# A change to a kernel

A Trainium2 kernel in raw Bass for eight cores. Each change is traced through the code before it is run; then its result is given, and at the end why.

## The inputs

From the reference program:

~~~python
kernel_name = 'mk_flamingo_gated_d1_seqx_r4_ea8c8d'
~~~

The reference program's inputs, by name, type and shape, before any split over the cores:

~~~text
x: float32 [8, 256, 1024]
ctx_4096: float32 [8, 256, 1024]
g_xattn: float32 [1]
g_ffn: float32 [1]
L0_ffn_rmsnorm_weight: float32 [1024]
L0_ffn_Wg: float32 [2752, 1024]
L0_ffn_Wu: float32 [2752, 1024]
L0_ffn_Wd: float32 [1024, 2752]
~~~

## The kernel

This version passes the check below. Parts that the changes do not touch are left out, as marked.

~~~python
import math
from contextlib import ExitStack
import concourse.bass as bass
from concourse import mybir
from concourse.alu_op_type import AluOpType as ALU
F32 = mybir.dt.float32
BF16 = mybir.dt.bfloat16
F16 = mybir.dt.float16
ACT = mybir.ActivationFunctionType
AX_X = mybir.AxisListType.X
AX_XY = mybir.AxisListType.XY
CORES = 8
P = 128
B, L, D, I = 8, 2 * P, 1024, 2752
HALF = D // 2
HEADS = HALF // P
NT = L // P
NK = D // P
NI = -(-I // P)
LAST = I - (NI - 1) * P
TOPK = int(2 * math.log(L))
MAGIC = 1.5 * 2.0 ** 23
HALF_MAGIC = 1536.0
LOW_MAGIC = MAGIC + 0x6600
QMAX = 127.0
TAKEN = -3.0e38
LN_EPS = 1e-5
RMS_EPS = 1e-6
assert 8 < TOPK < 16 and LAST == P // 2 and B == CORES
UNITS = NI + NK
WD_SLOTS = 3
SLOT_OF = [0, 1, 2, 3, 0, 1, 2, 3, 0, 1, 2, 3, 4, 5, 6, 7, 0, 1, 2, 3, 4, 5]
GU_SLOTS = 8
WD_ROOM = [0, 1, 2, 3, 4, 5, 6, 1]
WD_ROOMS = 7
WD_OVER = 8
WD_SPLIT = 14 * P
LAST_SPLIT = 7 * P
WT_SLOTS = 14
WDT_SLOTS = 6
WORK_BANKS = 4
T_SLOTS = 4
C_FWD = 0
C_FWDS = 2 * P
C_FWDU = 4 * P
C_INV = 6 * P
C_AGG = C_INV + 4 * P
C_SUM = C_AGG + 4 * P
C_IDENT = C_SUM + P
C_END = C_IDENT + P
T_FWD = 0
T_INV = 2 * P
T_IDENT = 6 * P
T_HELD = 7 * P
T_END = 9 * P
def dft_constants():
    import numpy as np
    t = np.arange(L, dtype=np.float64)[:, None]
    out = np.zeros((P, T_END), np.float64)
    for eo in range(2):
        f = (2 * np.arange(64) + eo)[None, :]
        re, im = np.cos(2 * np.pi * f * t / L), -np.sin(2 * np.pi * f * t / L)
        m = np.concatenate([re, im], axis=1)
        if eo == 0:
            m[:, 64] = np.cos(np.pi * t[:, 0])
        out[:, T_FWD + eo * P:T_FWD + (eo + 1) * P] = m[:P]
        out[P - 1, T_HELD + eo * P:T_HELD + (eo + 1) * P] = m[P - 1:].sum(axis=0)
        lag = np.arange(L)[None, :]
        c = 2 * np.cos(2 * np.pi * f.T * lag / L) / L
        s = 2 * np.sin(2 * np.pi * f.T * lag / L) / L
        inv_plain = np.concatenate([c, c], axis=0)
        inv_corr = np.concatenate([s, -s], axis=0)
        if eo == 0:
            inv_plain[0] = 1.0 / L
            inv_plain[64] = np.cos(np.pi * lag[0]) / L
            inv_corr[0] = 0.0
            inv_corr[64] = 0.0
        for kind, m in enumerate((inv_plain, inv_corr)):
            j = 2 * kind + eo
            out[:, T_INV + j * P:T_INV + (j + 1) * P] = m[:, :P]
    out[:, T_IDENT:T_IDENT + P] = np.eye(P)
    return out.astype(np.float32)
def rows(i):
    return P if i < NI - 1 else LAST
def tiles_of(u):
    if u < NI - 1:
        return [(0, NK), (NK, 2 * NK)]
    if u == NI - 1:
        return [(0, NK)]
    return [(a, min(a + NK, NI)) for a in range(0, NI, NK)]
Q_AFTER = 11
RMS_LOAD = 9
DOWN_LOAD = 20
TRANSPOSED = []
for _u in range(UNITS):
    if _u == Q_AFTER:
        TRANSPOSED += [("q", t) for t in range(NT)]
    TRANSPOSED += [(_u, n) for n in range(len(tiles_of(_u)))]
PAIRS = NK // 2
WEIGHTS_AT = (1, 4)
ABREAST = 2
POOL_ADDS = 2
ROWS_AT = 2
def _two(*names):
    return [name + (i,) for name in names for i in range(2)]
WORK = (_two(("k", 0), ("ks", 0), ("q", 0)) + [("corr", 0, 1), ("corr", 0, 0)]
        + _two(("k", 1), ("u", 0), ("q", 1), ("u", 1), ("wt", 0)) + [("wf", 0, i) for i in range(4)]
        + [("corr", 1, 1), ("corr", 1, 0)] + [("agg", 0, 0), ("agg", 0, 1)] + _two(("wt", 1),)
        + [("wf", 1, i) for i in range(4)] + [("agg", 1, 0), ("agg", 1, 1)] + [("s",), None]
        + [("gu", i) for i in range(NI)]
        + [("rows", 0), ("mx",), ("rb",)] + [("down", c) for c in range(ROWS_AT)]
        + [("rows", 1)] + [("down", c) for c in range(ROWS_AT, PAIRS)] + [("last",)])
def work_use(*name):
    at = WORK.index(name)
    return at % WORK_BANKS, sum(WORK[n] is not None for n in range(at % WORK_BANKS, at, WORK_BANKS))
def transposed_before(u, n):
    return TRANSPOSED.index((u, n))
SCALED = [18, 20, 22, 23, 24, 25, 26, 27, 28, 28, 28]
TRANSPOSED_BY = [14, 16, 18, 20, 21, 22, 23, 23, 23, 23, 24]
ROUNDED = [(0, 0, 4), (0, 4, 8), (0, 8, 14), (0, 14, NI), (1, 0, 12), (1, 12, NI)]
def split(u):
    return WD_SPLIT if u < UNITS - 1 else LAST_SPLIT
def rounded_before(u):
    return 2 * u if u < NI else 2 * NI - 1 + u - NI
def program(nc, io, out):
    ctx = ExitStack()
    with ctx:
        def sb(name, shape, dt=F32):
            return ctx.enter_context(nc.sbuf_tensor(name, shape, dt))
        def sem(name):
            return ctx.enter_context(nc.semaphore(name))
# ... lines 132 to 136 left out
        ident16 = sb("ident16", [P, P], F16)
        am = sb("am", [P, UNITS, 2])
        ws = sb("ws", [P, UNITS, 2])
        rw = sb("rw", [P, UNITS, 2])
        ram = sb("ram", [P, UNITS, 2])
        wsu_last = sb("wsu_last", [P, 1])
        gates = sb("gates", [P, 2])
# ... lines 144 to 150 left out
        Z = sb("Z", [P, HEADS])
# ... lines 152 to 157 left out
        REGION = 24 * D
        region = sb("region", [P, REGION])
        taken = [0]
        def part(n):
            taken[0] += n
            assert taken[0] <= REGION
            return region[:, taken[0] - n:taken[0]]
        def quarters(ap):
            return ap.rearrange("p (k e c) -> p k e c", k=2, e=2)
        def halves(ap):
            return ap.rearrange("p (e c) -> p e c", e=2)
        def heads(ap):
            return ap.rearrange("p (n l) -> p n l", n=HEADS)
        EXTRA_AT = (NI + 4) * L + NI * L // 2
        ck = part(2 * D).rearrange("p (t d) -> p t d", t=NT)
        KS_1, US_1, PT = (quarters(part(2 * D)) for _ in range(3))
        CR = heads(part(D))
# ... lines 175 to 178 left out
        R, W = (heads(part(D)) for _ in range(2))
        qf = halves(part(D))
        KS, US = [KS_0, KS_1], [US_0, US_1]
# ... lines 182 to 184 left out
        WT = halves(part(D))
        ODD = heads(part(HALF))
        taken[0] = 0
        GROUPS = [(0, 8), (8, 16), (16, 18)]
        hid = part((NI + 1 + len(GROUPS)) * L).rearrange("p (n l e) -> p n l e", l=L, e=2)
        q2_room = part(NI * L // 2)
        q2_pairs = q2_room.bitcast(BF16).rearrange("p (n l e) -> p n l e", l=L, e=2)
        wdT = part(WDT_SLOTS * NI * P // 2).bitcast(BF16).rearrange("p (s n d) -> p s n d", s=WDT_SLOTS, n=NI)
        more_raw = region[:, EXTRA_AT:EXTRA_AT + 4 * 2 * D]
        U_room = part(max(NT * D, I))
        U = U_room[:, 0:NT * D].rearrange("p (t d) -> p t d", t=NT)
        qT = part(NK * L // 2).bitcast(BF16).rearrange("p (k l) -> p k l", k=NK)
        gs = [part(2 * L).rearrange("p (i l) -> p i l", i=2) for _ in range(2)]
        mx, sbc = part(L), part(L)
        dg = part(L).rearrange("p (t k) -> p t k", t=NT)
        dg2 = part(L).rearrange("p (t k) -> p t k", t=NT)
        def hidden_unit(i):
            return hid[:, i // 2, :, i % 2]
        wsd_rows = const[:, 0:NK * P].rearrange("p (j d) -> p j d", j=NK)
        dgw = const[:, NK * P:2 * NK * P].rearrange("p (j d) -> p j d", j=NK)
        o = gs
        work = ctx.enter_context(nc.psum_tensor("work", [P, WORK_BANKS, 512], F32))
        slots = ctx.enter_context(nc.psum_tensor("slots", [P, T_SLOTS, NK, P], F16))
        fwd_in = sem("fwd_in")
        swapped_table_done = sem("swapped_table_done")
        held_table_copied = sem("held_table_copied")
        held_table_in = sem("held_table_in")
        agg_table_done = sem("agg_table_done")
        sum_table_zeroed = sem("sum_table_zeroed")
        const_in = sem("const_in")
        gate_in = sem("gate_in")
        rms_in = sem("rms_in")
        k_swapped = sem("k_swapped")
        u_swapped = [sem(f"u_swapped{h}") for h in range(2)]
        x_in = [[sem(f"x_in{t}_{c}") for c in range(2)] for t in range(NT)]
        ctx_in = [sem(f"ctx_in{h}") for h in range(2)]
        fold_done = [sem(f"fold_done{h}") for h in range(2)]
        gu_in = [sem(f"gu_in{n}") for n in range(GU_SLOTS)]
        wd_in = [sem(f"wd_in{n}") for n in range(WD_ROOMS)]
        wsu_in = sem("wsu_in")
        result_out = sem("result_out")
        bank_full = [sem(f"bank_full{n}") for n in range(WORK_BANKS)]
        bank_free = [sem(f"bank_free{n}") for n in range(WORK_BANKS)]
        slot_full, slot_free = sem("slot_full"), sem("slot_free")
        set_up = sem("set_up")
        gate_done = sem("gate_done")
        row_max_done = sem("row_max_done")
        row_scale_done = sem("row_scale_done")
        row_inverse_done = sem("row_inverse_done")
        max_inverse_done = sem("max_inverse_done")
        rounded_by_pool = sem("rounded_by_pool")
        rest_rounded = sem("rest_rounded")
        stats_done = sem("stats_done")
        mean_done = sem("mean_done")
        var_done = sem("var_done")
        rstd_done = sem("rstd_done")
        shift_done = sem("shift_done")
        queries_done = sem("queries_done")
        ident_done = sem("ident_done")
        products_done = sem("products_done")
        corr_done = sem("corr_done")
        top8_done = sem("top8_done")
        nmax_done = sem("nmax_done")
        taken8_done = sem("taken8_done")
        top16_done = sem("top16_done")
        pad_done = sem("pad_done")
        taken16_done = sem("taken16_done")
        exp_done = sem("exp_done")
        mask_done = sem("mask_done")
        inverse_sum_done = sem("inverse_sum_done")
        weights_done = sem("weights_done")
        key_prod_done = sem("key_prod_done")
        weighted_done = sem("weighted_done")
        held_prod_done = sem("held_prod_done")
        x1_done = sem("x1_done")
        stats2_done = sem("stats2_done")
        mean2_done = sem("mean2_done")
        var2_done = sem("var2_done")
        rstd2_done = sem("rstd2_done")
        centred_done = sem("centred_done")
        token_max_done = sem("token_max_done")
        rstd2_sq_done = sem("rstd2_sq_done")
        mean_sq_done = sem("mean_sq_done")
        mean_sq_eps_done = sem("mean_sq_eps_done")
        rms_root_done = sem("rms_root_done")
        norm_scale_done = sem("norm_scale_done")
# ... lines 271 to 285 left out
        hidden_scale_done = sem("hidden_scale_done")
        hidden_inverse_done = sem("hidden_inverse_done")
        out_scale_done = sem("out_scale_done")
        hidden_diag_done = sem("hidden_diag_done")
        hidden_scaled = sem("hidden_scaled")
        hidden_rounded = sem("hidden_rounded")
        row_diag_done = sem("row_diag_done")
        down_scaled = sem("down_scaled")
        out_done = sem("out_done")
        last_hidden_done = sem("last_hidden_done")
        ident = const[:, C_IDENT:C_END]
        def table(first, j):
            return const[:, first + j * P:first + (j + 1) * P]
        def agg_table(j):
            return table(C_INV, j) if j < 2 else table(C_AGG, j)
        def low(ap):
            return ap.bitcast(F16).rearrange("p (n two) -> p n two", two=2)[:, :, 0]
        def raw_gu(u):
            at, n = SLOT_OF[u] % 4 * 2 * D, 2 if u < NI - 1 else 1
            room = raw if SLOT_OF[u] < 4 else more_raw
            return room[:, at:at + n * D].rearrange("p (g d) -> p g d", g=n)
        wT_room = wT[:, WD_OVER:WT_SLOTS].rearrange("p s g k d -> p (s g k d)").bitcast(F32)
        def raw_wd(j):
            room = WD_ROOM[j]
            if room == 0:
                return q2_room[:, 0:I]
            if room == 1:
                return U_room[:, 0:I]
            if room > 4:
                at = (room - 5) * I
                return wT_room[:, at:at + I]
            at = (room - 2) * I
            return raw[:, at:at + I]
        def raw_range(u):
            if u < NI:
                at = SLOT_OF[u] * 2 * D
                return at, at + (2 * D if u < NI - 1 else D)
            at = (WD_ROOM[u - NI] - 2) * I
            return at, at + I
        def raw_before(u):
            a0, a1 = raw_range(u)
            if u == NI + 1:
                return TRANSPOSED.index(("q", NT - 1)) + 1
            if u < NI:
                over = [v for v in range(u) if SLOT_OF[v] == SLOT_OF[u]]
            elif 2 <= WD_ROOM[u - NI] <= 4:
                over = [v for v in range(NI) if SLOT_OF[v] < 4 and raw_range(v)[0] < a1 and a0 < raw_range(v)[1]]
            else:
                over = [v for v in range(NI, u) if WD_ROOM[v - NI] == WD_ROOM[u - NI]]
            return transposed_before(over[-1], len(tiles_of(over[-1])) - 1) + 1 if over else 0
        def loads_before(u):
            if u < NI:
                return sum(1 for v in range(u) if SLOT_OF[v] == SLOT_OF[u])
            return WD_ROOM[:u - NI].count(WD_ROOM[u - NI])
        def full(eng, *name):
            b, n = work_use(*name)
            eng.wait_ge(bank_full[b], n + 1)
            return work[:, b, :]
        def freed(*name):
            return bank_free[work_use(*name)[0]]
        def wait_emptied(eng, *name):
            b, n = work_use(*name)
            eng.wait_ge(bank_free[b], n + 1)
        x_d = io["x"].rearrange("(t p) d -> p t d", p=P)
        c_d = io["ctx"].rearrange("(t p) d -> p t d", p=P)
        wd_d = io["wd"].rearrange("(j p) i -> j p i", p=P)
        out_d = out.rearrange("(t p) d -> p t d", p=P)
        block = ctx.enter_context(nc.Block())
        @block.sync
        def _(sp):
            def load(u):
                if raw_before(u):
                    sp.wait_ge(slot_full, raw_before(u))
                if u < NI and SLOT_OF[u] >= 4 and not loads_before(u):
                    full(sp, "agg", 0, 1)
                if u < NI - 1:
                    sp.dma_start(raw_gu(u), io["wgu"][u]).then_inc(gu_in[SLOT_OF[u]], 16)
                elif u == NI - 1:
                    sp.dma_start(raw_gu(u)[:, 0, :], io["wgu_last"]).then_inc(gu_in[SLOT_OF[u]], 16)
                else:
                    j = u - NI
                    if WD_ROOM[j] == 0:
                        full(sp, "agg", 1, 1)
                    if WD_ROOM[j] > 4:
                        full(sp, "gu", WT_SLOTS - 1)
                    sp.dma_start(raw_wd(j), wd_d[j]).then_inc(wd_in[WD_ROOM[j]], 16)
            def swap_held(h):
                for i in range(2):
                    wait_emptied(sp, "u", h, i)
                last = ck[P - 1:P, 1, h * HALF:(h + 1) * HALF]
                for dst, src in ((US[h][64:P, 1], US[h][0:64, 0]), (US[h][1:64, 1], US[h][65:P, 0]),
                                 (US[h][0:1, 1, 1], US[h][64:65, 0, 1]),
                                 (US[h][0:1, 1, 0], last)):
                    sp.dma_start(dst, src).then_inc(u_swapped[h], 16)
            for h in range(2):
                c = slice(h * HALF, (h + 1) * HALF)
                sp.dma_start(ck[:, :, c], c_d[:, :, c]).then_inc(ctx_in[h], 16)
                if h == 0:
                    sp.dma_start(const[:, C_FWD:C_FWDS], io["const"][:, T_FWD:T_INV]).then_inc(fwd_in, 16)
                    for t in range(NT):
                        for half in range(2):
                            d = slice(half * HALF, (half + 1) * HALF)
                            sp.dma_start(xl[:, t, d], x_d[:, t, d]).then_inc(x_in[t][half], 16)
                    load(0)
                    load(1)
                    for at, first, end in ((C_IDENT, T_IDENT, T_HELD), (C_INV, T_INV, T_IDENT)):
                        sp.dma_start(const[:, at:at + end - first], io["const"][:, first:end]).then_inc(const_in, 16)
                    sp.wait_ge(held_table_copied, 1)
                    sp.dma_start(const[P - 1:P, C_FWDU:C_INV], io["const"][P - 1:P, T_HELD:T_END]).then_inc(held_table_in, 16)
            for n, name in enumerate(("g_x", "g_f")):
                sp.dma_start(gates[:, n:n + 1], io[name].partition_broadcast(P)).then_inc(gate_in, 16)
            for u in range(2, RMS_LOAD):
                load(u)
                if u == 4:
                    swap_held(0)
            swap_held(1)
            sp.wait_ge(u_swapped[1], 64)
            sp.dma_start(w_rms, io["w_rms"].partition_broadcast(P)).then_inc(rms_in, 16)
            for u in [*range(RMS_LOAD, DOWN_LOAD), NI, *range(DOWN_LOAD, NI), *range(NI + 1, UNITS)]:
                load(u)
                if u == NI + 3:
                    sp.wait_ge(row_scale_done, NI)
                    sp.dma_start(wsu_last[0:LAST, :], ws[LAST:P, NI - 1, 0:1]).then_inc(wsu_in, 16)
            tiles = [(j, 0, NT) for j in range(PAIRS - 1)] + [(PAIRS - 1, t, t + 1) for t in range(NT)]
            for n, (j, t0, t1) in enumerate(tiles):
                sp.wait_ge(out_done, n + 1)
                c = slice(j * 2 * P, (j + 1) * 2 * P)
                sp.dma_start(out_d[:, t0:t1, c], xl[:, t0:t1, c]).then_inc(result_out, 16)
            sp.wait_ge(result_out, 16 * len(tiles))
        @block.gpsimd
        def _(pool):
            done = [0]
            def weights(end):
                for u in range(done[0], end):
                    n = 2 if u < NI - 1 else 1
                    pool.wait_ge(max_inverse_done, u + 1)
                    pool.tensor_scalar(rw[:, u, 0:n], ram[:, u, 0:n], QMAX, 1.0e8, ALU.mult, ALU.min).then_inc(row_inverse_done, 1)
                    pool.tensor_scalar(ws[:, u, 0:n], am[:, u, 0:n], 1.0 / QMAX, 1e-8, ALU.mult, ALU.max).then_inc(row_scale_done, 1)
                    pool.wait_ge(row_inverse_done, u + 1)
                    if u < NI:
                        for g in range(2 if u < NI - 1 else 1):
                            pool.tensor_scalar(raw_gu(u)[:, g, :], raw_gu(u)[:, g, :], rw[:, u, g:g + 1], LOW_MAGIC,
                                               ALU.mult, ALU.add).then_inc(rounded_by_pool, 1)
                    else:
                        t = raw_wd(u - NI)[:, 0:split(u)]
                        pool.tensor_scalar(t, t, rw[:, u, 0:1], LOW_MAGIC, ALU.mult, ALU.add).then_inc(rounded_by_pool, 1)
                done[0] = max(end, done[0])
            def fold_second():
                c = slice(HALF, D)
                pool.wait_ge(ctx_in[1], 16)
                for dst, src, reader in ((kf, ck[:, :, c], "ks"), (qf, qn, "q")):
                    if reader == "q":
                        pool.wait_ge(queries_done, 4)
                    full(pool, reader, 0, 1)
                    pool.tensor_tensor(dst[:, 0, :], src[:, 0, :], src[:, 1, :], ALU.add).then_inc(fold_done[1], 1)
                    pool.tensor_tensor(dst[:, 1, :], src[:, 0, :], src[:, 1, :], ALU.subtract).then_inc(fold_done[1], 1)
            def products():
                full(pool, "corr", 0, 0)
                for i in range(2):
                    wait_emptied(pool, "q", 1, i)
                for n in range(2):
                    if n == 0:
                        for i in range(2):
                            wait_emptied(pool, "k", 1, i)
                    else:
                        pool.wait_ge(k_swapped, 32)
                    pool.tensor_tensor(PT[:, n], q_1, KS[1][:, n], ALU.mult).then_inc(products_done, 1)
            def key_products(h):
                for i in range(2):
                    wait_emptied(pool, "wf", h, i)
                for k in range(2):
                    pool.tensor_tensor(KS[h][:, k], KS[h][:, k], WS[h], ALU.mult).then_inc(key_prod_done, 1)
            def held_products(h):
                for k in range(2):
                    pool.wait_ge(weighted_done, 2 * h + k + 1)
                    pool.tensor_tensor(US[h][:, k], US[h][:, k], WS[h], ALU.mult).then_inc(held_prod_done, 1)
# ... lines 462 to 474 left out
            key_products(0)
            held_products(0)
            weights(8)
            key_products(1)
            held_products(1)
            weights(Q_AFTER)
            pool.wait_ge(var2_done, NT)
            pool.tensor_tensor(rstd2, veps2, minus_half[:, :], ALU.pow).then_inc(rstd2_done, 1)
            pool.wait_ge(x1_done, 4)
            pool.memset(hidden_unit(NI - 1), 0.0).then_inc(last_zeroed, 1)
            pool.wait_ge(mean_sq_eps_done, 1)
            pool.tensor_tensor(r2, ms2, minus_half[:, :], ALU.pow).then_inc(rms_root_done, 1)
            weights(Q_AFTER)
            for p in range(NI // 2 - 1):
                weights(SCALED[p - 1] if p else Q_AFTER + 5)
                for i in (2 * p, 2 * p + 1):
                    wait_emptied(pool, "gu", i)
                    pool.wait_ge(silu_done, i + 1)
                    pool.tensor_tensor(hidden_unit(i), hidden_unit(i), gs[p % 2][:, i % 2, :], ALU.mult).then_inc(hidden_done, 1)
            weights(SCALED[-1])
            weights(UNITS)
            for j in range(POOL_ADDS):
                pool.wait_ge(down_scaled, 2 * (j + 1))
                c = slice(j * 2 * P, (j + 1) * 2 * P)
                pool.tensor_tensor(xl[:, :, c], xl[:, :, c], o[j % 2][:, :, :], ALU.add).then_inc(out_done, 1)
        @block.scalar
        def _(act):
            done = [0]
            def empty_slot(at, out_ap, src):
                act.wait_ge(slot_full, at + 1)
                act.activation(out_ap, src, ACT.Copy, bias=-HALF_MAGIC).then_inc(slot_free, 1)
            def weights(end):
                for u in range(done[0], end):
                    if WT_SLOTS <= u < NI:
                        b, n = work_use("gu", u - WT_SLOTS)
                        act.wait_ge(bank_full[b], n + 1)
                    j = u - NI
                    if j >= WDT_SLOTS:
                        b, n = work_use("down", (j - WDT_SLOTS) // 2)
                        act.wait_ge(bank_full[b], n + 1)
                    for n, (b0, b1) in enumerate(tiles_of(u)):
                        at = transposed_before(u, n)
                        dst = wT[:, u % WT_SLOTS, n] if u < NI else wdT[:, j % WDT_SLOTS, b0:b1, :]
                        empty_slot(at, dst, slots[:, at % T_SLOTS, 0:b1 - b0, :])
                done[0] = max(end, done[0])
            rounded = [NI]
            def round_down(end):
                for u in range(rounded[0], end):
                    act.wait_ge(row_inverse_done, u + 1)
                    t = raw_wd(u - NI)[:, split(u):I]
                    act.activation(t, t, ACT.Copy, bias=LOW_MAGIC, scale=rw[:, u, 0:1]).then_inc(rest_rounded, 1)
                rounded[0] = max(end, rounded[0])
            def normalise_second():
                act.wait_ge(fold_done[0], 4)
                for t in range(NT):
                    act.activation(qn[:, t, :], xl[:, t, HALF:D], ACT.Identity,
                                   bias=nmr[:, t:t + 1], scale=rstd[:, t:t + 1]).then_inc(queries_done, 1)
            def empty(out_ap, *name):
                act.activation(out_ap, full(act, *name), ACT.Copy).then_inc(freed(*name), 1)
            def keys(h):
                for i in range(2):
                    empty(KS[h][:, 0, i, :], "k", h, i)
                if h == 0:
                    for i in range(2):
                        empty(KS[h][:, 1, i, :], "ks", h, i)
            def swap_keys():
                for i in range(2):
                    wait_emptied(act, "k", 1, i)
                for to in (0, 64):
                    act.dma_start(KS[1][to:to + 64, 1], KS[1][64 - to:P - to, 0]).then_inc(k_swapped, 16)
            def held(h):
                for i in range(2):
                    empty(US[h][:, 0, i, :], "u", h, i)
            def odd(h):
                if h == 1:
                    act.wait_ge(corr_done, 2)
                act.activation(ODD[:, :, :], heads(full(act, "corr", h, 1)), ACT.Copy).then_inc(freed("corr", h, 1), 1)
            def exponents(h):
                act.wait_ge(nmax_done, h + 1)
                if h == 1:
                    full(act, "wt", 0, 1)
                for n in range(HEADS):
                    act.activation(W[:, n, :], CR[:, n, :], ACT.Exp, bias=nmax[:, n:n + 1]).then_inc(exp_done, 1)
            def normalise_weights(h):
                act.wait_ge(inverse_sum_done, h + 1)
                for n in range(HEADS):
                    act.activation(W[:, n, :], W[:, n, :], ACT.Copy, scale=rz[:, n:n + 1]).then_inc(weights_done, 1)
            def weight_spectra(h, step):
                if step == 0:
                    if h == 1:
                        full(act, "wf", 0, 3)
                    for i in range(2):
                        empty(WT[:, i, :], "wt", h, i)
                else:
                    for i in range(2):
                        empty(WS[h][:, i, :], "wf", h, i)
# ... lines 571 to 573 left out
            for half in range(2):
                act.activation(swapped[:, :, half, :], forward[:, :, 1 - half, :], ACT.Copy).then_inc(swapped_table_done, 1)
            act.activation(const[:, C_FWDU:C_INV], const[:, C_FWD:C_FWDS], ACT.Copy).then_inc(held_table_copied, 1)
            keys(0)
            normalise_second()
            act.wait_ge(const_in, 32)
            act.activation(ident16[:, :], ident, ACT.Copy).then_inc(ident_done, 1)
            act.activation(const[:, C_AGG + 2 * P:C_SUM], const[:, C_INV + 2 * P:C_AGG], ACT.Copy,
                           scale=-1.0).then_inc(agg_table_done, 1)
            act.wait_ge(gate_in, 32)
# ... lines 584 to 607 left out
            for t in range(NT):
                act.activation(U[:, t, :], U[:, t, :], ACT.Copy, bias=LOW_MAGIC, scale=sc[:, t:t + 1]).then_inc(tokens_rounded, 1)
            act.wait_ge(token_scale_done, 1)
            for t in range(NT):
                act.activation(dg[:, t, :], ident, ACT.Copy, scale=s[:, t:t + 1]).then_inc(token_diag_done, 1)
            for t in range(NT):
                at = transposed_before("q", t)
                empty_slot(at, qT[:, :, t * P:(t + 1) * P], slots[:, at % T_SLOTS])
            act.activation(sbc, full(act, "s")[:, 0:L], ACT.Copy).then_inc(freed("s"), 1)
            def down_scale(j):
                act.wait_ge(row_scale_done, NI + j + 1)
                act.activation(dgw[:, j, :], ident, ACT.Copy, scale=ws[:, NI + j, 0:1]).then_inc(row_diag_done, 1)
            for p in range(NI // 2):
                weights((done[0] + TRANSPOSED_BY[p]) // 2)
                for i in (2 * p, 2 * p + 1):
# ... lines 623 to 626 left out
                    if p < NI // 2 - 1:
                        b = work_use("gu", i)[0]
                        act.activation(hidden_unit(i), work[:, b, L:2 * L], ACT.Copy,
                                       scale=ws[:, i, 1:2]).then_inc(freed("gu", i), 1)
                if p == NI // 2 - 2:
# ... lines 632 to 640 left out
            def down_rows(n):
                empty(wsd_rows[:, n * NK // 2:(n + 1) * NK // 2, :], "rows", n)
            down_rows(0)
            weights(SCALED[-1])
            round_down(UNITS - 1)
            for j in range(NK // 2, NK):
                down_scale(j)
            weights(UNITS)
            down_rows(1)
        @block.vector
        def _(dve):
            done = [0]
            def link(ins, s_, n):
                ins.then_inc(s_, 1)
                dve.wait_ge(s_, n)
            def largest_rows(u):
                if u < NI:
                    dve.wait_ge(gu_in[SLOT_OF[u]], 16 * (loads_before(u) + 1))
                    src = raw_gu(u)
                else:
                    j = u - NI
                    dve.wait_ge(wd_in[WD_ROOM[j]], 16 * (loads_before(u) + 1))
                    src = raw_wd(j)
                n = 2 if u < NI - 1 else 1
                dve.tensor_reduce(am[:, u, 0:n], src, AX_X, ALU.max, apply_absolute_value=True).then_inc(row_max_done, 1)
            def inverse_maxima(u):
                n = 2 if u < NI - 1 else 1
                dve.wait_ge(row_max_done, u + 1)
                dve.reciprocal(ram[:, u, 0:n], am[:, u, 0:n]).then_inc(max_inverse_done, 1)
            def weights(end):
                for u in range(done[0], end):
                    largest_rows(u)
                    inverse_maxima(u)
                done[0] = max(end, done[0])
            def fold(dst, src, n):
                dve.tensor_tensor(dst[:, n, :], src[:, 0, :], src[:, 1, :],
                                  (ALU.add, ALU.subtract)[n]).then_inc(fold_done[0], 1)
            def products():
                for i in range(2):
                    full(dve, "q", 0, i)
                b = work_use("q", 0, 0)[0]
                queries = work[:, b:b + 2, :]
                for n in range(2):
                    for i in range(2):
                        wait_emptied(dve, ("k", "ks")[n], 0, i)
                    dve.tensor_tensor(PT[:, n], queries, KS[0][:, n], ALU.mult).then_inc(products_done, 1)
                dve.wait_ge(products_done, 2)
                for i in range(2):
                    dve.sem_inc(freed("q", 0, i), 1)
            def correlations(h):
                even = heads(full(dve, "corr", h, 0))
                wait_emptied(dve, "corr", h, 1)
                if h == 1:
                    dve.wait_ge(exp_done, HEADS)
                dve.tensor_tensor(CR[:, :, 0:P], even, ODD[:, :, :], ALU.add).then_inc(corr_done, 1)
                dve.tensor_tensor(CR[:, :, P:L], even, ODD[:, :, :], ALU.subtract).then_inc(corr_done, 1)
                dve.wait_ge(corr_done, 2 * (h + 1))
                dve.sem_inc(freed("corr", h, 0), 1)
# ... lines 699 to 715 left out
            def keep(h):
                for n in range(HEADS):
                    dve.wait_ge(taken16_done, HEADS * h + n + 1)
                    dve.wait_ge(exp_done, HEADS * h + n + 1)
                    dve.scalar_tensor_tensor(out=W[:, n, :], in0=R[:, n, :], scalar=-1.0e38, in1=W[:, n, :],
                                             op0=ALU.is_lt, op1=ALU.mult, accum_out=Z[:, n:n + 1]).then_inc(mask_done, 1)
                dve.wait_ge(mask_done, HEADS * (h + 1))
                if h == 1:
                    dve.wait_ge(weights_done, HEADS)
                dve.reciprocal(rz[:, :], Z[:, :]).then_inc(inverse_sum_done, 1)
            def weighted(h):
                dve.wait_ge(u_swapped[h], 64)
                for i in (2, 3):
                    full(dve, "wf", h, i)
                b = work_use("wf", h, 2)[0]
                spectrum = work[:, b:b + 2, :]
                for k in range(2):
                    dve.tensor_tensor(S1[h][:, k], US[h][:, k], spectrum, ALU.mult).then_inc(weighted_done, 1)
                dve.wait_ge(weighted_done, 2 * (h + 1))
                for i in (2, 3):
                    dve.sem_inc(freed("wf", h, i), 1)
            def residual(h, t):
                c = slice(h * HALF, (h + 1) * HALF)
                dve.wait_ge(gate_done, 1)
                dve.scalar_tensor_tensor(out=xl[:, t, c], in0=full(dve, "agg", h, t), scalar=tanhs[:, 0:1],
                                         in1=xl[:, t, c], op0=ALU.mult, op1=ALU.add).then_inc(x1_done, 1)
                dve.wait_ge(x1_done, 2 * h + t + 1)
                dve.sem_inc(freed("agg", h, t), 1)
                dve.bn_stats(bn[:, 1, t, h, :], xl[:, t, c]).then_inc(stats2_done, 1)
# ... lines 745 to 783 left out
            def normalised(t):
                dve.wait_ge(stats2_done, NT + t + 1)
                dve.bn_aggr(mv2[:, t, :], bn[:, 1, t, :, :]).then_inc(mean2_done, 1)
                dve.wait_ge(mean2_done, t + 1)
                dve.tensor_scalar(veps2[:, t:t + 1], mv2[:, t, 1:2], LN_EPS, None, ALU.add).then_inc(var2_done, 1)
                dve.scalar_tensor_tensor(out=U[:, t, :], in0=xl[:, t, :], scalar=mv2[:, t, 0:1], in1=w_rms,
                                         op0=ALU.subtract, op1=ALU.mult).then_inc(centred_done, 1)
            def largest_token(t):
                dve.wait_ge(centred_done, t + 1)
                dve.tensor_reduce(amx[:, t:t + 1], U[:, t, :], AX_X, ALU.max, apply_absolute_value=True).then_inc(token_max_done, 1)
# ... lines 794 to 813 left out
            def gate(p):
                for i in (2 * p, 2 * p + 1):
                    full(dve, "gu", i)
                if p == 0:
                    wait_emptied(dve, "s")
                if p >= 2:
                    dve.wait_ge(hidden_done, 2 * (p - 1))
                b = work_use("gu", 2 * p)[0]
                dve.tensor_tensor(gs[p % 2][:, :, :], work[:, b:b + 2, 0:L],
                                  sbc.unsqueeze(1).broadcast_to([P, 2, L]), ALU.mult).then_inc(gate_scaled, 1)
            def last_gate(i):
                n, p = rows(i), i // 2
                bank = full(dve, "gu", i)
                dve.wait_ge(hidden_done, 2 * (p - 1))
                dve.tensor_tensor(gs[p % 2][0:n, i % 2, :], bank[0:n, 0:L], sbc[0:n, :], ALU.mult).then_inc(gate_scaled, 1)
            def hidden(i):
                n, p = rows(i), i // 2
                if i == NI - 1:
                    dve.wait_ge(wsu_in, 16)
                    dve.wait_ge(last_zeroed, 1)
                scale = ws[0:n, i, 1:2] if i < NI - 1 else wsu_last[0:n, :]
                dve.wait_ge(silu_done, i + 1)
                b = work_use("gu", i)[0]
                dve.scalar_tensor_tensor(out=hidden_unit(i)[0:n], in0=work[0:n, b, L:2 * L], scalar=scale,
                                         in1=gs[p % 2][0:n, i % 2, :], op0=ALU.mult, op1=ALU.mult).then_inc(last_hidden_done, 1)
            def largest_of_group(p):
                for g, (g0, g1) in enumerate(GROUPS):
                    if g1 == 2 * p:
                        dve.wait_ge(hidden_done, g1)
                        dve.tensor_reduce(hidden_unit(NI + 1 + g), hid[:, g0 // 2:g1 // 2].rearrange("p n l e -> p l n e"),
                                          AX_XY, ALU.max,
                                          apply_absolute_value=True).then_inc(group_done, 1)
            for p in range(NI // 2 - 1):
                gate(p)
                weights(SCALED[p])
                largest_of_group(p)
            last_gate(NI - 2)
            last_gate(NI - 1)
            dve.wait_ge(hidden_done, NI - 2)
            dve.wait_ge(group_done, len(GROUPS))
            dve.tensor_reduce(hidden_unit(NI), hid[:, NI // 2 - 2:NI // 2 + 2:3].rearrange("p n l e -> p l n e"), AX_XY,
                              ALU.max, apply_absolute_value=True).then_inc(groups_joined, 1)
            hidden(NI - 2)
            hidden(NI - 1)
            dve.wait_ge(last_hidden_done, 2)
            for i in (NI - 2, NI - 1):
                dve.sem_inc(freed("gu", i), 1)
            dve.wait_ge(groups_joined, 1)
            dve.tensor_reduce(mx, hid[:, NI // 2 - 1:NI // 2 + 1].rearrange("p n l e -> p l n e"), AX_XY, ALU.max,
                              apply_absolute_value=True).then_inc(hidden_max_done, 1)
            dve.wait_ge(scale_127_done, 1)
            bank = full(dve, "mx")
            link(dve.tensor_reduce(hm, bank[:, 0:L].rearrange("p (t k) -> p t k", t=NT), AX_X, ALU.max), token_hidden_max_done, 1)
            dve.sem_inc(freed("mx"), 1)
            for t in range(NT):
                dve.tensor_scalar(s2[:, t:t + 1], hm[:, t:t + 1], s_127[:, t:t + 1], 1e-8, ALU.mult,
                                  ALU.max).then_inc(hidden_scale_done, 1)
            dve.wait_ge(hidden_scale_done, NT)
            link(dve.reciprocal(rs2, s2), hidden_inverse_done, 1)
            for t in range(NT):
                dve.tensor_scalar(dg2[:, t, :], ident, rs2[:, t:t + 1], s[:, t:t + 1], ALU.mult,
                                  ALU.mult).then_inc(hidden_diag_done, 1)
            link(dve.tensor_scalar(s2g, s2, tanhs[:, 1:2], None, ALU.mult), out_scale_done, 1)
            scales = full(dve, "rb")[:, 0:L]
            for n, (t, g0, g1) in enumerate(ROUNDED):
                c = slice(t * P, (t + 1) * P)
                part_of = hid[:, g0 // 2:g1 // 2, c].rearrange("p n l e -> p n (l e)")
                both = hid[:, g0 // 2:g1 // 2, c]
                dve.tensor_tensor(both, both, scales[:, c].unsqueeze(1).unsqueeze(3).broadcast_to([P, (g1 - g0) // 2, P, 2]),
                                  ALU.mult).then_inc(hidden_scaled, 1)
                dve.wait_ge(hidden_scaled, n + 1)
                if n == len(ROUNDED) - 1:
                    dve.sem_inc(freed("rb"), 1)
                dve.tensor_scalar(q2_pairs[:, g0 // 2:g1 // 2, c].rearrange("p n l e -> p n (l e)"), part_of, MAGIC, -MAGIC, ALU.add, ALU.add).then_inc(hidden_rounded, 1)
            def scale_down(j, t, bank):
                dve.scalar_tensor_tensor(out=o[j % 2][:, t, :], in0=bank[:, t * 2 * P:(t + 1) * 2 * P],
                                         scalar=s2g[:, t:t + 1], in1=wsd_rows[:, 2 * j:2 * j + 2, :].rearrange("p j d -> p (j d)"),
                                         op0=ALU.mult, op1=ALU.mult).then_inc(down_scaled, 1)
            def add(j, t0, t1):
                c = slice(j * 2 * P, (j + 1) * 2 * P)
                dve.tensor_tensor(xl[:, t0:t1, c], xl[:, t0:t1, c], o[j % 2][:, t0:t1, :], ALU.add).then_inc(out_done, 1)
            weights(UNITS)
            t = raw_wd(NK - 1)[:, LAST_SPLIT:I]
            dve.wait_ge(row_inverse_done, UNITS)
            dve.wait_ge(rest_rounded, NK - 1)
            dve.tensor_scalar(t, t, rw[:, UNITS - 1, 0:1], LOW_MAGIC, ALU.mult, ALU.add).then_inc(rest_rounded, 1)
            for j in range(PAIRS - 1):
                bank = full(dve, "down", j)
                wait_emptied(dve, "rows", 2 * j // PAIRS)
                if j >= 2:
                    dve.wait_ge(out_done, j - 1)
                for t in range(NT):
                    scale_down(j, t, bank)
                dve.wait_ge(down_scaled, 2 * (j + 1))
                dve.sem_inc(freed("down", j), 1)
                if j >= POOL_ADDS:
                    dve.wait_ge(out_done, j)
                    add(j, 0, NT)
            dve.wait_ge(out_done, PAIRS - 2)
            for t, name in enumerate((("down", PAIRS - 1), ("last",))):
                scale_down(PAIRS - 1, t, full(dve, *name))
                dve.wait_ge(down_scaled, 2 * PAIRS - 1 + t)
                add(PAIRS - 1, t, t + 1)
        @block.tensor
        def _(pe):
            done = [0]
            def use(*name):
                b, n = work_use(*name)
                if n:
                    pe.wait_ge(bank_free[b], n)
                return work[:, b, :]
            def filled(mm, *name):
                mm.then_inc(bank_full[work_use(*name)[0]], 1)
            def slot(u, n):
                at = transposed_before(u, n)
                if at >= T_SLOTS:
                    pe.wait_ge(slot_free, at - T_SLOTS + 1)
                return slots[:, at % T_SLOTS]
            def weights(end):
                for u in range(done[0], end):
                    for n, (b0, b1) in enumerate(tiles_of(u)):
                        dst = slot(u, n)
                        for blk in range(b0, b1):
                            if u < NI:
                                if blk == b0:
                                    pe.wait_ge(rounded_by_pool, rounded_before(u) + n + 1)
                                src = raw_gu(u)[:, n, (blk - b0) * P:(blk - b0 + 1) * P]
                                mm = pe.transpose(dst[:, blk - b0, :], low(src), ident16[:, :])
                            else:
                                if blk == 0:
                                    pe.wait_ge(rounded_by_pool, rounded_before(u) + 1)
                                if blk == split(u) // P:
                                    pe.wait_ge(rest_rounded, u - NI + 1)
                                r = rows(blk)
                                mm = pe.transpose(dst[0:r, blk - b0, :], low(raw_wd(u - NI)[:, blk * P:blk * P + r]),
                                                  ident16[:, :])
                        mm.then_inc(slot_full, 1)
                done[0] = max(end, done[0])
            def spectrum(name, first, src, h):
                for i in range(2):
                    filled(pe.matmul(use(name, h, i), table(first, i), src[:, i, :], start=True, stop=True), name, h, i)
            def spectra(h):
                pe.wait_ge(fold_done[h], 2)
                spectrum("k", C_FWD, kf, h)
                if h == 0:
                    pe.wait_ge(swapped_table_done, 2)
                    spectrum("ks", C_FWDS, kf, h)
                else:
                    held(0)
                pe.wait_ge(fold_done[h], 4)
                spectrum("q", C_FWD, qf, h)
            def held(h):
                pe.wait_ge(held_table_in, 16)
                last = ck[:, 1, h * HALF:(h + 1) * HALF].unsqueeze(1).broadcast_to([P, 2, HALF])
                spectrum("u", C_FWDU, last, h)
            def correlations(h):
                pe.wait_ge(products_done, 2 * (h + 1))
                for eo in (1, 0):
                    bank = heads(use("corr", h, eo))
                    for n in range(HEADS):
                        for kind in range(2):
                            mm = pe.matmul(bank[:, n, :], PT[:, kind, eo, n * P:(n + 1) * P], table(C_INV, 2 * kind + eo),
                                           start=(kind == 0), stop=(kind == 1))
                    filled(mm, "corr", h, eo)
            def weight_transposes(h):
                pe.wait_ge(weights_done, HEADS * (h + 1))
                for half in range(2):
                    bank = use("wt", h, half)
                    for n in range(HEADS):
                        mm = pe.transpose(bank[:, n * P:(n + 1) * P], W[:, n, half * P:(half + 1) * P], ident)
                    filled(mm, "wt", h, half)
            def weight_spectra(h):
                for i in range(4):
                    if i % 2 == 0:
                        wait_emptied(pe, "wt", h, i // 2)
                    filled(pe.matmul(use("wf", h, i), table(C_FWD, i % 2), WT[:, i // 2, :], start=True, stop=True),
                           "wf", h, i)
# ... lines 991 to 1030 left out
            for t in range(NT):
                dst = slot("q", t)
                pe.wait_ge(tokens_rounded, t + 1)
                for k in range(NK):
                    mm = pe.transpose(dst[:, k, :], low(U[:, t, k * P:(k + 1) * P]), ident16[:, :])
                mm.then_inc(slot_full, 1)
            pe.wait_ge(token_diag_done, 2)
            filled(pe.matmul(use("s")[:, 0:L], ones[:, :], dg[:, :, :], start=True, stop=True), "s")
            def gate_up(i):
                n = rows(i)
                bank = use("gu", i)
                last = transposed_before(i, len(tiles_of(i)) - 1)
                pe.wait_ge(slot_free, max(last, transposed_before("q", NT - 1)) + 1)
                for g in range(2):
# ... lines 1045 to 1047 left out
                        else:
                            w = wT[:, i % WT_SLOTS, 0, k, g * LAST:(g + 1) * LAST]
                        mm = pe.matmul(bank[0:n, g * L:(g + 1) * L], w, qT[:, k, :], start=(k == 0), stop=(k == NK - 1))
                filled(mm, "gu", i)
            weights(Q_AFTER + 2)
            for i in range(NI):
                gate_up(i)
                weights(TRANSPOSED_BY[i // 2] if i % 2 else (done[0] + TRANSPOSED_BY[i // 2]) // 2)
            def down_scales(n):
                pe.wait_ge(row_diag_done, (n + 1) * NK // 2)
                filled(pe.matmul(use("rows", n), ones[:, :], dgw[:, n * NK // 2:(n + 1) * NK // 2, :],
                                 start=True, stop=True), "rows", n)
            down_scales(0)
            weights(TRANSPOSED_BY[-1] + 1)
            bank = use("mx")
            pe.wait_ge(hidden_max_done, 1)
            for t in range(NT):
                mm = pe.transpose(bank[:, t * P:(t + 1) * P], mx[:, t * P:(t + 1) * P], ident)
            filled(mm, "mx")
            weights(NI + 2 * ABREAST)
            pe.wait_ge(hidden_diag_done, 2)
            filled(pe.matmul(use("rb")[:, 0:L], ones[:, :], dg2[:, :, :], start=True, stop=True), "rb")
            def down(c, t, i0=0, i1=NI):
                b, _ = work_use("down", c) if (c, t) != (PAIRS - 1, NT - 1) else work_use("last")
                at = 2 * c % WDT_SLOTS
                for i in range(i0, i1):
                    n = rows(i)
                    mm = pe.matmul(work[:, b, t * 2 * P:(t + 1) * 2 * P], q2_pairs[0:n, i // 2, t * P:(t + 1) * P, i % 2],
                                   wdT[0:n, at:at + 2, i, :], start=(i == 0), stop=(i == NI - 1))
                return mm
            def down_pair_there(c):
                use("down", c)
                u = NI + 2 * c + 1
                pe.wait_ge(slot_free, transposed_before(u, len(tiles_of(u)) - 1) + 1)
            weights(NI + 2 * ABREAST)
            for n, (t, i0, i1) in enumerate(ROUNDED):
                if n in WEIGHTS_AT:
                    weights(NI + 2 * ABREAST + 1 + WEIGHTS_AT.index(n))
                pe.wait_ge(hidden_rounded, n + 1)
                for c in range(ABREAST):
                    if n == 0:
                        down_pair_there(c)
                    mm = down(c, t, i0, i1)
                    if n == len(ROUNDED) - 1:
                        filled(mm, "down", c)
            for c in range(ABREAST, PAIRS):
                down_pair_there(c)
                for t in range(NT):
                    if (c, t) == (PAIRS - 1, NT - 1):
                        filled(mm, "down", c)
                        use("last")
                    mm = down(c, t)
                    if (c, t) == (ABREAST, 0):
                        weights(UNITS)
                        down_scales(1)
                filled(mm, *(("down", c) if c < PAIRS - 1 else ("last",)))
INPUTS = {"x": "x", "ctx": "ctx_4096", "g_x": "g_xattn", "g_f": "g_ffn", "w_rms": "L0_ffn_rmsnorm_weight",
          "wd": "L0_ffn_Wd"}
def kernel(**inputs):
    import numpy as np
    import concourse.bacc as bacc
    from concourse.bass_utils import run_bass_kernel_spmd
    nc = bacc.Bacc("TRN2", target_bir_lowering=False, num_devices=CORES)
    arrays = {k: np.ascontiguousarray(inputs[name]) for k, name in INPUTS.items()}
    gate, up = inputs["L0_ffn_Wg"], inputs["L0_ffn_Wu"]
    whole = (NI - 1) * P
    arrays["wgu"] = np.ascontiguousarray(
# ... lines 1115 to 1120 left out
    io = {k[3:]: nc.dram_tensor(k, a.shape, mybir.dt.from_np(a.dtype), kind="ExternalInput").ap()
          for k, a in maps[0].items()}
    out = nc.dram_tensor("out", (L, D), F32, kind="ExternalOutput").ap()
# ... lines 1124 to 1127 left out
~~~

## The check

Each version is built for the chip and then run in the instruction-level simulator with its race detector on. The run must end, and the outputs must be finite and agree with the reference within bounds. A version can fail by a data race, a semaphore race, a deadlock, NaN or inf, wrong values, a read of memory that it has not written, or a refusal by the build. The simulator fills memory that was never written with NaN and refuses most reads of bytes that still belong to an earlier tile.

## Change 1, to the kernel above

~~~diff
--- before.py
+++ after.py
@@ -38,6 +38,7 @@
 LAST_SPLIT = 7 * P
 WT_SLOTS = 14
 WDT_SLOTS = 6
+TURNED_BY_DMA = (NI, NI + 1)
 WORK_BANKS = 4
 T_SLOTS = 4
 C_FWD = 0
@@ -95,7 +96,8 @@
 for _u in range(UNITS):
     if _u == Q_AFTER:
         TRANSPOSED += [("q", t) for t in range(NT)]
-    TRANSPOSED += [(_u, n) for n in range(len(tiles_of(_u)))]
+    if _u not in TURNED_BY_DMA:
+        TRANSPOSED += [(_u, n) for n in range(len(tiles_of(_u)))]
 PAIRS = NK // 2
 WEIGHTS_AT = (1, 4)
 ABREAST = 2
@@ -222,6 +224,7 @@
         gu_in = [sem(f"gu_in{n}") for n in range(GU_SLOTS)]
         wd_in = [sem(f"wd_in{n}") for n in range(WD_ROOMS)]
         wsu_in = sem("wsu_in")
+        wd_turned = [sem(f"wd_turned{n}") for n in range(len(TURNED_BY_DMA))]
         result_out = sem("result_out")
         bank_full = [sem(f"bank_full{n}") for n in range(WORK_BANKS)]
         bank_free = [sem(f"bank_free{n}") for n in range(WORK_BANKS)]
@@ -234,6 +237,7 @@
         max_inverse_done = sem("max_inverse_done")
         rounded_by_pool = sem("rounded_by_pool")
         rest_rounded = sem("rest_rounded")
+        narrowed = sem("narrowed")
         stats_done = sem("stats_done")
         mean_done = sem("mean_done")
         var_done = sem("var_done")
@@ -316,6 +320,8 @@
                 return wT_room[:, at:at + I]
             at = (room - 2) * I
             return raw[:, at:at + I]
+        def narrow_wd(j):
+            return raw_wd(j).bitcast(BF16)[:, 0:NI * P]
         def raw_range(u):
             if u < NI:
                 at = SLOT_OF[u] * 2 * D
@@ -331,7 +337,7 @@
             elif 2 <= WD_ROOM[u - NI] <= 4:
                 over = [v for v in range(NI) if SLOT_OF[v] < 4 and raw_range(v)[0] < a1 and a0 < raw_range(v)[1]]
             else:
-                over = [v for v in range(NI, u) if WD_ROOM[v - NI] == WD_ROOM[u - NI]]
+                over = [v for v in range(NI, u) if v not in TURNED_BY_DMA and WD_ROOM[v - NI] == WD_ROOM[u - NI]]
             return transposed_before(over[-1], len(tiles_of(over[-1])) - 1) + 1 if over else 0
         def loads_before(u):
             if u < NI:
@@ -402,6 +408,11 @@
             sp.wait_ge(u_swapped[1], 64)
             sp.dma_start(w_rms, io["w_rms"].partition_broadcast(P)).then_inc(rms_in, 16)
             for u in [*range(RMS_LOAD, DOWN_LOAD), NI, *range(DOWN_LOAD, NI), *range(NI + 1, UNITS)]:
+                if u == UNITS - 1:
+                    for n, v in enumerate(TURNED_BY_DMA):
+                        sp.wait_ge(narrowed, n + 1)
+                        sp.dma_start_transpose(wdT[:, v - NI, :, :], narrow_wd(v - NI)).then_inc(wd_turned[n], 16)
+                    sp.wait_ge(wd_turned[-1], 16)
                 load(u)
                 if u == NI + 3:
                     sp.wait_ge(row_scale_done, NI)
@@ -505,6 +516,9 @@
                 act.activation(out_ap, src, ACT.Copy, bias=-HALF_MAGIC).then_inc(slot_free, 1)
             def weights(end):
                 for u in range(done[0], end):
+                    if u in TURNED_BY_DMA:
+                        narrow_down(u)
+                        continue
                     if WT_SLOTS <= u < NI:
                         b, n = work_use("gu", u - WT_SLOTS)
                         act.wait_ge(bank_full[b], n + 1)
@@ -517,6 +531,11 @@
                         dst = wT[:, u % WT_SLOTS, n] if u < NI else wdT[:, j % WDT_SLOTS, b0:b1, :]
                         empty_slot(at, dst, slots[:, at % T_SLOTS, 0:b1 - b0, :])
                 done[0] = max(end, done[0])
+            def narrow_down(u):
+                act.wait_ge(rounded_by_pool, rounded_before(u) + 1)
+                act.wait_ge(rest_rounded, u - NI + 1)
+                act.activation(raw_wd(u - NI).bitcast(BF16)[:, 0:I], low(raw_wd(u - NI)), ACT.Copy,
+                               bias=-HALF_MAGIC).then_inc(narrowed, 1)
             rounded = [NI]
             def round_down(end):
                 for u in range(rounded[0], end):
@@ -931,6 +950,8 @@
                 return slots[:, at % T_SLOTS]
             def weights(end):
                 for u in range(done[0], end):
+                    if u in TURNED_BY_DMA:
+                        continue
                     for n, (b0, b1) in enumerate(tiles_of(u)):
                         dst = slot(u, n)
                         for blk in range(b0, b1):
@@ -1078,6 +1099,10 @@
             def down_pair_there(c):
                 use("down", c)
                 u = NI + 2 * c + 1
+                if u in TURNED_BY_DMA:
+                    for turned in wd_turned:
+                        pe.wait_ge(turned, 16)
+                    return
                 pe.wait_ge(slot_free, transposed_before(u, len(tiles_of(u)) - 1) + 1)
             weights(NI + 2 * ABREAST)
             for n, (t, i0, i1) in enumerate(ROUNDED):
~~~

### Trace

1. The hunks, in order.
   - `TURNED_BY_DMA = (NI, NI + 1)`: NI = 22, so these are units 22 and 23 (j = 0, 1).
   - `TRANSPOSED` loses three entries for each of those units. This shifts every later slot index.
   - Semaphores `wd_turned[0..1]` and `narrowed` are added.
   - `narrow_wd(j)`: the first 2816 BF16 elements of `raw_wd(j)`.
   - `raw_before`: unit 29 shares room 1 with unit 23 and no longer looks up unit 23.
   - SP: before `load(29)`, two transposing DMAs go from rooms 0 and 1 into `wdT` slots 0 and 1, followed by a wait on `wd_turned[1]`.
   - ACT: `weights` calls `narrow_down` for the two units in place of emptying slots.
   - PE: `weights` skips both units, and `down_pair_there(0)` waits for both `wd_turned`.

2. Slot numbering. Units 0 to 20 give 42 entries, unit 21 one, and the queries two, so indices 0..44 are used and (24, 0) is index 45. PE and ACT both take `at` from `transposed_before`, and both skip 22 and 23, so `slot_full` and `slot_free` counts agree. (24, 0) waits for `slot_free` 42, (25, 0) at index 48 for 45, and (29, 2) at index 62 for 59. No lookup of a missing key remains: `raw_before(23)` returns on the query index, room 0 has no earlier user, and room 1's list is filtered. `down_pair_there(1)` uses unit 25. The numbering holds.

3. Can ACT wait on itself? `narrow_down(22)` waits for `rest_rounded` 1, which ACT's own `round_down` supplies. Some calls of it lie in the left-out part of the ACT gate loop. Before the change, emptying (22, 1) needed PE's transpose of block 14, which waited `rest_rounded, u - NI + 1`, with the same value. ACT therefore already had to round unit 22 before emptying it, and likewise unit 23. The pool counts also match: `rounded_before(22) + 1` = 44 and `rounded_before(23) + 1` = 45. No new self-wait appears.

4. The in-place narrowing. `low` reads F16 element k at byte 4k, and the output goes to byte 2k. A write of element k never passes the read position of a later element, so an ascending stream keeps its source. The low half is 0x6600 + q, which is 1536 + q in F16. Subtracting `HALF_MAGIC` leaves q with |q| ≤ 127, exact in BF16. ACT writes SBUF here, so no PSUM width rule applies.

5. The tail of the source. `narrow_wd` covers 2816 elements while ACT writes 2752. Elements 2752..2815 lie in words 1376..1407, inside the 2752 loaded and rounded words. They are written memory, and their halves are finite as BF16. After the turn they land on partitions 64..127 of block 21, and `down` reads only `0:n` with n = 64 there. This suspicion closes.

6. Is the DMA form legal? The Trainium skill's DMA page asks for HWDGE, an SBUF destination, 2-byte elements, a partition count that is a multiple of 16 and 32-byte alignment. SP is HWDGE, the type is BF16, there are 128 partitions, and a `wdT` slot is 22*128*2 = 5632 bytes, a multiple of 32. `wdT` starts 9472 words into the region, 37888 bytes, also a multiple of 32. Both transposes go from one queue, so the two-stream corruption does not arise. How the builder maps a [128, 2816] source onto [128, 22, 128] is not printed; block order n, then d, is the natural reading and is what `down` needs.

7. Does the destination overwrite live bytes? `EXTRA_AT` = 26*256 + 22*128 = 9472 words, exactly where `wdT` starts, so `more_raw` slots 4 and 5 (units 20 and 21) lie under `wdT` slots 0 and 1. The DMA waits `narrowed`. ACT narrows 22 only after emptying 20 and 21 in `weights`, which needs their `slot_full`, so PE's reads of that raw data are over. Reuse of `wdT` slot 0 by unit 28 waits for `bank_full` of ("down", 0), behind PE's `wd_turned` waits. The destination is ordered.

8. Does SP stall the rest? The transposes follow `load(28)`, whose room 6 waits for ("gu", 13). `narrowed` 2 needs ACT to reach unit 23, at the latest in `weights(SCALED[-1])`, and no ACT step before that needs unit 29. DVE reads unit 29 in `weights(UNITS)` after the rounding loop. PE's wait on `wd_turned` precedes only down work. No cycle shows. `load(29)` writes room 1 after `wd_turned[-1]` reaches 16, so the DMA's read of room 1 is finished.

9. Room 0 remains. Its source is `q2_room[:, 0:I]`, and the same storage is `q2_pairs = q2_room.bitcast(BF16)...`. DVE writes it in the `ROUNDED` loop: trip 0 (t = 0, groups 0..8) covers pairs 0..3, the last trip (t = 1, groups 12..22) pairs 6..10. What keeps that write behind the DMA's read of unit 22?
   - DVE's last waits before trip 0 are `full(dve, "rb")`, the scale and inverse semaphores, and `hidden_scaled`. None is `wd_turned`.
   - PE fills "rb" after `weights(NI + 2 * ABREAST)`, up to unit 25. Earlier this included unit 22's transposes, and that program order was what placed PE's reads of room 0 before DVE's write. PE now skips unit 22.

10. Does another path carry it? PE's slot for (25, 1), index 49, waits for `slot_free` 46, meaning ACT has emptied (24, 0). ACT narrowed 22 and 23 earlier in its strict FIFO. So ACT's accesses to room 0 are ordered before "rb". That proves only that the DMAs may be issued, not that they have read. `wd_turned` is waited on in two places: SP before `load(29)`, and PE in `down_pair_there(0)`. The latter comes after `pe.wait_ge(hidden_rounded, 1)`, so after DVE's first write to room 0. SP's later signal, `wd_in[1]` at 32, is awaited by DVE only in `weights(UNITS)`, after all six rounding trips. The left-out lines are unchanged and cannot wait on the new semaphore. The path does not exist.

11. The overlap in bytes: the DMA reads bytes 0..5631 of each room 0 partition. Pair 0 at t = 0 writes bytes 0..511, so the first rounding trip already touches the DMA's source. Where SP is late, unit 22 is turned with activation values in it; where it is early, the numbers are right but the accesses stay unordered.

12. Weighing. The slot counts, narrowing arithmetic, destination and room 1 all close. The write-after-read between the DMA of unit 22 and DVE's `q2_pairs` writes has no ordering edge on any schedule, and a race detector should meet it. A build refusal of the transposing DMA is a smaller risk, as are wrong values from its block mapping. The forecast is a data race on `q2_room`.

Verdict before the run: it fails with a data race (chance of passing: 12 in 100).

### Result

The version failed with a data race.

~~~text
RaceCondition: Single-core race (core 0)
WRITE(region) without proper synchronization with prior op READ(region) that updates wd_turned0 to 16, but this WRITE only waited on wd_turned0 >= 0. The prior op is SDMA packets on HWDGE queue of SP (qSPDynamicHW) engines 0,1,2,3,4,5,6,7,8,9,10,11,12,13,14,15 (#51 on engine 0).
Prior Instruction I-136 :  SP DmaTransposeAnt wait:S[narrowed]>=1 out=[dt.bfloat16@region_set+18944:[[49152, 128], [128, 22], [1, 128]]] in=[dt.bfloat16@region_set+13312:[[49152, 128], [1, 2816]]] tile_src_rows=16 tile_src_cols=128  update:S[wd_turned0]+=16
Current Instruction I-1171 : DVE TensorScalarPtr wait:S[hidden_scaled]>=1 out=[dt.bfloat16@region_set+13312:[[49152, 128], [512, 2], [1, 256]]] in=[dt.float32@region_set:[[24576, 128], [512, 2], [1, 256]], 12582912, -12582912] op0=AluOpType.add reverse0=False op1=AluOpType.add reverse1=False apply_transpose=False is_tensor_scalar_addr=False is_scalar_tensor_tensor=False is_tensor_tensor_scan=False negate_second_output=False  update:S[hidden_rounded]++1
~~~

## Why change 1 failed

Another version passed the same check. Against the failing version:

~~~diff
--- before.py
+++ after.py
@@ -893,6 +893,7 @@
                 dve.tensor_scalar(dg2[:, t, :], ident, rs2[:, t:t + 1], s[:, t:t + 1], ALU.mult,
                                   ALU.mult).then_inc(hidden_diag_done, 1)
             link(dve.tensor_scalar(s2g, s2, tanhs[:, 1:2], None, ALU.mult), out_scale_done, 1)
+            dve.wait_ge(wd_turned[0], 16)
             scales = full(dve, "rb")[:, 0:L]
             for n, (t, g0, g1) in enumerate(ROUNDED):
                 c = slice(t * P, (t + 1) * P)
~~~

`narrow_wd(0)` is a view of room 0, `q2_room`, which is also the storage of `q2_pairs`. SP's `dma_start_transpose` (I-136) reads it from element 13312, 2816 elements per partition, and signals only `wd_turned[0]`. DVE's first rounding `tensor_scalar` (I-1171) writes from the same element 13312, two pairs of 256 elements. It waits for "rb" and `hidden_scaled`, never for `wd_turned[0]`; the message reports that wait as >= 0.

In the kernel before the change, PE itself transposed unit 22 out of room 0 before its matmul filled "rb", so `full(dve, "rb")` covered those reads. The change makes PE skip the unit. PE's new wait in `down_pair_there(0)` comes after `hidden_rounded` 1, and SP's comes before `load(UNITS - 1)`, a load that DVE awaits only in `weights(UNITS)` after the rounding loop, so neither orders the write behind the DMA's read. ACT's narrowing is ordered, but it only permits the DMA to be issued.

The added `dve.wait_ge(wd_turned[0], 16)` stands before the whole `ROUNDED` loop and cures the race. The deciding rule, from the DMA skill page: only the full completion increment shows that all of a DMA has landed, hence that it has finished its reads. A chip could be harmed: a late transpose would put rounded activations into `wdT` slot 0. Not run on a chip.

The trace in hindsight. Steps 9 to 11 decided it: the shared storage, the PE order that was lost, and the two `wd_turned` waits that come too late.

Step 9 has one false count: "trip 0 (t = 0, groups 0..8) covers pairs 0..3". `ROUNDED[0]` is `(0, 0, 4)`, so trip 0 covers pairs 0 and 1, as the `[512, 2]` of I-1171 shows. The overlap of step 11 stands unchanged, since pair 0 is included.

Step 3 rested partly on left-out `round_down` calls, and step 6 guessed the block order of the transpose. The passing version settles for the simulator the build refusal, block mapping and deadlock doubts. It also leaves room 1 and the destination as they were, with no race reported.

To carry over. When reads of a buffer move from an engine to a DMA, find which later writer relied on the old engine's program order, and check that this writer waits for the DMA's full completion count before its first write to any alias of the source.
